# A change to a kernel

A Trainium2 kernel in raw Bass. Each change is traced through the code before it is run; then its result is given, and at the end why.

## The kernel

This version passes the check below.

~~~python
from contextlib import ExitStack
import concourse.bass as bass
from concourse import mybir
F32 = mybir.dt.float32
I32 = mybir.dt.int32
ALU = mybir.AluOpType
ACT = mybir.ActivationFunctionType
P = 128
Q = 32
F = 27
D = 128
PACK = P // Q
HF = (F - 1) // 2
SLOTS = HF + 1
NC = (SLOTS + PACK - 1) // PACK
SPARE = Q - F
R = 125
MAXC = 10
SCALARS = (2, 5, 7)
HOT = 8
EARLY = (0, 0, 2, 2, 2, 1, 1, 2)
def bottom_places():
    places, first = [], 0
    used = SLOTS % PACK
    if used:
        places.append((0, Q * (PACK - used), Q * used, NC - 1))
        first = Q * (PACK - used)
    for k in range(SLOTS):
        count = min(SPARE, D - first)
        if count > 0:
            places.append((first, count, Q * (k % PACK) + F, k // PACK))
            first += count
    assert first == D
    return places
def build_tower(nc, bottom, ids, ids_hot, tables, gathered, hot, w_bottom, w_inter, b1, w2, b2, w3, ident_in, hot_row_in, mask_in, out):
    B = bottom.shape[0]
    T = B // P
    N1 = w_inter.shape[2]
    M1 = N1 // P
    N2 = w2.shape[2]
    M2 = N2 // P
    G = len(gathered)
    H = len(hot)
    GROUPS = [list(range(f, min(f + 4, G))) for f in range(0, G, 4)]
    NG = len(GROUPS)
    NROWS = 3
    NTAB = 4
    HALF = Q // 2
    chunks = [tables[f].shape[0] // R for f in hot]
    WT = max(chunks) * D
    before = [sum(chunks[:n]) for n in range(H + 1)]
    NOV, NOS = 6, 4
    NDIST = 2
    by_vector = [(n, c) for n in range(H) for c in range(chunks[n]) if c % 8 not in SCALARS]
    by_scalar = [(n, c) for n in range(H) for c in range(chunks[n]) if c % 8 in SCALARS]
    def chunk_number(made, j):
        n, c = made[j]
        return before[n] + c
    def made_before(made, n, c=0):
        return sum(m < (n, c) for m in made)
    F32R = mybir.dt.float32r
    with ExitStack() as ctx:
        def sb(name, shape, dt=F32):
            return ctx.enter_context(nc.sbuf_tensor(name, shape, dt))
        def ps(name, shape):
            return ctx.enter_context(nc.psum_tensor(name, shape, F32))
        def sem(name):
            return ctx.enter_context(nc.semaphore(name))
        ids_sb = sb("ids_sb", [P, T, F], I32)
        rows = sb("rows", [P, NROWS, G, D])
        xt = sb("xt", [D, T, P, F])
        bot = sb("bot", [P, T, D])
        bot_t = sb("bot_t", [D, T, P])
        ident = sb("ident", [P, P])
        wb = sb("wb", [P, 2, N1])
        wbs = sb("wbs", [P, N1])
        wi = sb("wi", [P, NC, N1])
        w2_sb = sb("w2_sb", [P, M1, N2])
        w3_sb = sb("w3_sb", [P, M2])
        b1_sb = sb("b1_sb", [P, M1])
        b2_sb = sb("b2_sb", [P, M2])
        z = sb("z", [P, NC, T, P])
        h1 = sb("h1", [P, 2, M1, P])
        h2 = sb("h2", [P, 2, M2, P])
        y_sb = sb("y_sb", [1, B])
        mask = sb("mask", [P, NC], I32)
        hot_row = sb("hot_row", [P, 2, 2, MAXC])
        ids_i = sb("ids_i", [H, B], I32)
        ids_r = sb("ids_r", [H, B], F32R)
        spread = sb("spread", [H, H, P], F32R)
        tab = sb("tab", [R, NTAB, WT])
        tab_hi = sb("tab_hi", [R, 3, WT], F32R)
        tab_lo = sb("tab_lo", [R, 3, WT], F32R)
        onehot_v = sb("onehot_v", [R, NOV, B], F32R)
        onehot_s = sb("onehot_s", [R, NOS, B], F32R)
        distance = sb("distance", [R, NDIST, B])
        NTP = 2
        HM = M1 // 2
        tp = [ps(f"tp{k}", [P, 4, P]) for k in range(NTP)]
        gram = ps("gram", [P, Q, Q])
        h1_bank = [ps(f"h1_bank{k}", [P, 512]) for k in range(2)]
        h1_ps = [h1_bank[k][:, 0:HM * P].rearrange("p (m b) -> p m b", m=HM) for k in range(2)]
        h2_ps = ps("h2_ps", [P, 512])
        y_ps = ps("y_ps", [P, 512])
        ids_ps_v = [h2_ps, y_ps]
        ids_ps_s = [gram[:, k * HALF:(k + 1) * HALF, :].rearrange("p q c -> p (q c)") for k in range(2)]
        hot_ps = h1_bank
        last_h2_ps = [h2_ps[:, 0:P], tp[0][:, 0, :]]
        ids_in = sem("ids_in")
        ident_in_s = sem("ident_in")
        bot_in = sem("bot_in")
        wb_in = sem("wb_in")
        wi_in = sem("wi_in")
        w2_in = sem("w2_in")
        small_in = sem("small_in")
        row_in = [[sem(f"row_in{t}_{g}") for g in range(NG)] for t in range(T)]
        ids_hot_in = sem("ids_hot_in")
        hot_row_in_s = sem("hot_row_in_s")
        mask_in_s = sem("mask_in_s")
        tab_in = [sem(f"tab_in{k}") for k in range(NTAB)]
        ids_cast = sem("ids_cast")
        ids_v_spread = sem("ids_v_spread")
        ids_s_spread = sem("ids_s_spread")
        hi_ready = sem("hi_ready")
        lo_ready = sem("lo_ready")
        onehot_v_ready = sem("onehot_v_ready")
        onehot_s_ready = sem("onehot_s_ready")
        distance_ready = sem("distance_ready")
        onehot_used = sem("onehot_used")
        hot_copied = sem("hot_copied")
        turned = sem("turned")
        tp_copied_v = sem("tp_copied_v")
        tp_copied_s = sem("tp_copied_s")
        wbs_ready = sem("wbs_ready")
        wbs_placed = sem("wbs_placed")
        bottom_placed = sem("bottom_placed")
        z_zeroed = sem("z_zeroed")
        gram_ready = sem("gram_ready")
        far_columns = sem("far_columns")
        packed = sem("packed")
        h1_done = sem("h1_done")
        h1_v_ready = sem("h1_v_ready")
        h1_s_ready = sem("h1_s_ready")
        h2_done = sem("h2_done")
        h2_ready = sem("h2_ready")
        y_done = sem("y_done")
        y_ready = sem("y_ready")
        last_h2_done = sem("last_h2_done")
        last_h2_ready = [sem(f"last_h2_ready{m}") for m in range(M2)]
        out_done = sem("out_done")
        def bank(t, g):
            return 1 + t * NG + g
        early_before = [sum(EARLY[:n]) for n in range(H + 1)]
        EARLY_BANKS = early_before[H]
        def early(n):
            return range(early_before[n], early_before[n + 1])
        def copied_by(n):
            return (tp_copied_v, n // 2 + 1) if n % 2 == 0 else (tp_copied_s, (n + 1) // 2)
        def evacuate(copy, eng, n):
            eng.wait_ge(turned, n + 1)
            if n == 0:
                return copy(bot_t[:, :, :], tp[0][:, 0:T, :])
            t, g = (n - 1) // NG, (n - 1) % NG
            fs = GROUPS[g]
            src = tp[n % NTP][:, 0:len(fs), :].rearrange("d f b -> d b f")
            return copy(xt[:, t, :, fs[0]:fs[-1] + 1], src)
        def pack_operands(t, s, g, first):
            n = len(range(g, SLOTS, PACK))
            src = gram[Q * s:Q * s + F, :, first + g:first + g + PACK * (n - 1) + 1:PACK].rearrange("i q c -> i c q")
            return z[Q * g:Q * g + F, 0:n, t, Q * s:Q * s + Q], src, n
        block = ctx.enter_context(nc.Block())
        @block.sync
        def _(sp):
            sp.dma_start(ids_sb[:, :, :], ids.rearrange("(t p) f -> p t f", p=P)).then_inc(ids_in, 16)
            def load_table(n):
                src = tables[hot[n]].rearrange("(p c) d -> p (c d)", c=chunks[n])
                for p0, p1 in ((0, R // 16 * 16), (R // 16 * 16, R)):
                    sp.dma_start(tab[p0:p1, n % NTAB, 0:chunks[n] * D], src[p0:p1, :]).then_inc(tab_in[n % NTAB], 16)
            sp.dma_start(ids_i[:, :], ids_hot).then_inc(ids_hot_in, 16)
            sp.dma_start(ident[:, :], ident_in).then_inc(ident_in_s, 16)
            load_table(0)
            sp.dma_start(hot_row[:, :, :, :], hot_row_in).then_inc(hot_row_in_s, 16)
            for n in range(1, min(NTAB, H)):
                load_table(n)
            sp.dma_start(bot[:, :, :], bottom.rearrange("(t p) d -> p t d", p=P)).then_inc(bot_in, 16)
            sp.dma_start(wb[:, :, :], w_bottom).then_inc(wb_in, 16)
            for n in range(NTAB, H):
                sp.wait_ge(hi_ready, n - NTAB + 1)
                sp.wait_ge(lo_ready, n - NTAB + 1)
                load_table(n)
            sp.dma_start(wi[:, :, :], w_inter).then_inc(wi_in, 16)
            sp.dma_start(mask[:, :], mask_in).then_inc(mask_in_s, 16)
            sp.wait_ge(z_zeroed, 1)
            sp.wait_ge(*copied_by(0))
            for row, count, p, c in bottom_places():
                sp.dma_start(z[p:p + count, c, :, :], bot_t[row:row + count, :, :]).then_inc(bottom_placed, 16)
            sp.wait_ge(wi_in, 16)
            sp.wait_ge(wbs_ready, 1)
            for row, count, p, c in bottom_places():
                sp.dma_start(wi[p:p + count, c, :], wbs[row:row + count, :]).then_inc(wbs_placed, 16)
            sp.dma_start(b1_sb[:, :], b1).then_inc(small_in, 16)
            sp.dma_start(b2_sb[:, :], b2).then_inc(small_in, 16)
            sp.dma_start(w3_sb[:, :], w3).then_inc(small_in, 16)
            sp.dma_start(w2_sb[:, :, :], w2).then_inc(w2_in, 16)
            sp.wait_ge(y_ready, T)
            sp.dma_start(out.rearrange("b o -> o b"), y_sb[:, :]).then_inc(out_done, 16)
            sp.wait_ge(out_done, 16)
        @block.gpsimd
        def _(pool):
            pool.wait_ge(ids_in, 16)
            for t in range(T):
                for g, fs in enumerate(GROUPS):
                    if t >= NROWS:
                        pool.wait_ge(turned, bank(t - NROWS, g) + 1)
                    for k in fs:
                        f = gathered[k]
                        pool.indirect_dma_start(
                            rows[:, t % NROWS, k, :], None, tables[f],
                            bass.IndirectOffsetOnAxis(ap=ids_sb[:, t, f:f + 1], axis=0),
                        ).then_inc(row_in[t][g], 16)
        @block.tensor
        def _(pe):
            def spread_ids(n):
                if n == 0:
                    pe.wait_ge(ids_cast, 2)
                if n >= 2:
                    pe.wait_ge(onehot_v_ready, made_before(by_vector, n - 1))
                    pe.wait_ge(onehot_s_ready, made_before(by_scalar, n - 1))
                pe.matmul(ids_ps_v[n % 2][0:R, :], spread[:, n, 0:R], ids_r[:, :], start=True,
                          stop=True).then_inc(ids_v_spread, 1)
                pe.matmul(ids_ps_s[n % 2][0:R, :], spread[:, n, 0:R], ids_r[:, :],
                          start=True,
                          stop=True).then_inc(ids_s_spread, 1)
            def turn_bank(n):
                if n >= NTP:
                    pe.wait_ge(*copied_by(n - NTP))
                if n == 0:
                    pe.wait_ge(ident_in_s, 16)
                    pe.wait_ge(bot_in, 16)
                    sources = [bot[:, t, :] for t in range(T)]
                else:
                    t, g = (n - 1) // NG, (n - 1) % NG
                    pe.wait_ge(row_in[t][g], 16 * len(GROUPS[g]))
                    sources = [rows[:, t % NROWS, f, :] for f in GROUPS[g]]
                for k, source in enumerate(sources):
                    last = pe.transpose(tp[n % NTP][:, k, :], source, ident[:, :])
                last.then_inc(turned, 1)
            for n in range(min(2, H)):
                spread_ids(n)
            for n in range(H):
                pe.wait_ge(hi_ready, n + 1)
                if n >= 2:
                    pe.wait_ge(hot_copied, n - 1)
                for c in range(chunks[n]):
                    if (n, c) in by_vector:
                        j = by_vector.index((n, c))
                        pe.wait_ge(onehot_v_ready, j + 1)
                        onehot = onehot_v[:, j % NOV, :]
                    else:
                        j = by_scalar.index((n, c))
                        pe.wait_ge(onehot_s_ready, j + 1)
                        onehot = onehot_s[:, j % NOS, :]
                    cols = slice(c * D, (c + 1) * D)
                    pe.matmul(hot_ps[n % 2][:, :], tab_hi[:, n % 3, cols], onehot, start=(c == 0), stop=False)
                    if c == 0:
                        pe.wait_ge(lo_ready, n + 1)
                    pe.matmul(hot_ps[n % 2][:, :], tab_lo[:, n % 3, cols], onehot,
                              start=False, stop=(c == chunks[n] - 1)).then_inc(onehot_used, 1)
                    for k, b in enumerate(early(n)):
                        if c == 2 + 3 * k:
                            turn_bank(b)
                if n + 2 < H:
                    spread_ids(n + 2)
            def turn(t, groups):
                for g in groups:
                    if bank(t, g) >= EARLY_BANKS:
                        turn_bank(bank(t, g))
            def grams(t):
                pe.wait_ge(*copied_by(bank(t, NG - 1)))
                pe.wait_ge(*copied_by(bank(t, NG - 2)))
                if t == 0:
                    pe.wait_ge(hot_copied, H)
                    pe.wait_ge(onehot_s_ready, len(by_scalar))
                if t >= 1:
                    pe.wait_ge(packed, PACK * t)
                for pair in (range(0, PACK // 2), range(PACK // 2, PACK)):
                    for q in range(Q):
                        for s in pair:
                            x = xt[:, t, Q * s + q, :]
                            last = pe.matmul(gram[Q * s:Q * s + F, q, 0:F], x, x, start=True, stop=True)
                    last.then_inc(gram_ready, 1)
            def layer1(t, m):
                if m == 0:
                    if t == 0:
                        pe.wait_ge(wbs_placed, 16 * len(bottom_places()))
                        pe.wait_ge(bottom_placed, 16 * len(bottom_places()))
                    pe.wait_ge(packed, PACK * (t + 1))
                if t >= 1 and m % HM == 0:
                    pe.wait_ge(h1_s_ready if m == 0 else h1_v_ready, t)
                psum, cols = h1_ps[m // HM][:, m % HM, :], slice(m * P, (m + 1) * P)
                for c in range(NC):
                    last = pe.matmul(psum, wi[:, c, cols], z[:, c, t, :], start=(c == 0), stop=(c == NC - 1))
                if m % HM == HM - 1:
                    last.then_inc(h1_done, 1)
            def layer2(t):
                if t == 0:
                    pe.wait_ge(w2_in, 16)
                pe.wait_ge(h1_s_ready, t + 1)
                pe.wait_ge(h1_v_ready, t + 1)
                if t == 0:
                    pe.wait_ge(onehot_v_ready, len(by_vector))
                if t >= 1:
                    pe.wait_ge(h2_ready, t)
                for m in range(M2):
                    for c in range(M1):
                        last = pe.matmul(h2_ps[:, m * P:(m + 1) * P], w2_sb[:, c, m * P:(m + 1) * P],
                                         h1[:, t % 2, c, :], start=(c == 0), stop=(c == M1 - 1))
                last.then_inc(h2_done, 1)
            def layer3(t):
                if t == 0:
                    pe.wait_ge(small_in, 48)
                pe.wait_ge(h2_ready, t + 1)
                if t >= 1:
                    pe.wait_ge(y_ready, t)
                for m in range(M2):
                    last = pe.matmul(y_ps[0:1, 0:P], w3_sb[:, m:m + 1], h2[:, t % 2, m, :],
                                     start=(m == 0), stop=(m == M2 - 1))
                last.then_inc(y_done, 1)
            for t in range(T):
                turn(t, [0, 1])
                if t >= 1:
                    layer1(t - 1, 0)
                turn(t, [2])
                if t >= 1:
                    layer1(t - 1, 1)
                turn(t, [3])
                if t >= 1:
                    for m in range(HM, M1):
                        layer1(t - 1, m)
                if t >= 2:
                    layer3(t - 2)
                turn(t, range(4, NG))
                grams(t)
                if t >= 1:
                    layer2(t - 1)
            layer3(T - 2)
            t = T - 1
            for m in range(M1):
                layer1(t, m)
            pe.wait_ge(h2_ready, t)
            for c in range(M1):
                if c % HM == 0:
                    pe.wait_ge(h1_s_ready if c == 0 else h1_v_ready, T)
                for m in range(M2):
                    last = pe.matmul(last_h2_ps[m], w2_sb[:, c, m * P:(m + 1) * P], h1[:, t % 2, c, :],
                                     start=(c == 0), stop=(c == M1 - 1))
                    if c == M1 - 1:
                        last.then_inc(last_h2_done, 1)
            pe.wait_ge(y_ready, t)
            for m in range(M2):
                pe.wait_ge(last_h2_ready[m], 1)
                last = pe.matmul(y_ps[0:1, 0:P], w3_sb[:, m:m + 1], h2[:, t % 2, m, :],
                                 start=(m == 0), stop=(m == M2 - 1))
            last.then_inc(y_done, 1)
        @block.vector
        def _(dve):
            dve.wait_ge(ids_hot_in, 16)
            dve.tensor_copy(ids_r[:, :], ids_i[:, :]).then_inc(ids_cast, 1)
            dve.memset(z[0:Q * (SLOTS % PACK), NC - 1, :, :], 0.0).then_inc(z_zeroed, 1)
            def split_low(n):
                dve.wait_ge(hi_ready, n + 1)
                if n >= 3:
                    dve.wait_ge(onehot_used, before[n - 2])
                w = chunks[n] * D
                dve.tensor_tensor(tab_lo[:, n % 3, 0:w], tab[:, n % NTAB, 0:w], tab_hi[:, n % 3, 0:w].bitcast(F32),
                                  ALU.subtract).then_inc(lo_ready, 1)
            def move_banks(banks):
                for n in banks:
                    if n % 2 == 0:
                        evacuate(dve.tensor_copy, dve, n).then_inc(tp_copied_v, 1)
            dve.wait_ge(hot_row_in_s, 16)
            for n in range(H):
                dve.wait_ge(ids_v_spread, n + 1)
                for c in range(chunks[n]):
                    if n == 0 and c == 1:
                        split_low(0)
                    if n + 1 < H and c == chunks[n] // 2:
                        split_low(n + 1)
                    if (n, c) not in by_vector:
                        continue
                    j = by_vector.index((n, c))
                    if j >= NOV:
                        dve.wait_ge(onehot_used, chunk_number(by_vector, j - NOV) + 1)
                    dve.tensor_scalar(onehot_v[:, j % NOV, :], ids_ps_v[n % 2][0:R, :],
                                      hot_row[0:R, 0, int(chunks[n] != MAXC), c:c + 1], None,
                                      ALU.is_equal).then_inc(onehot_v_ready, 1)
                move_banks(early(n))
                if n == H - 3:
                    dve.wait_ge(wb_in, 16)
                    dve.tensor_tensor(wbs[:, :], wb[:, 0, :], wb[:, 1, :], ALU.add).then_inc(wbs_ready, 1)
            def move(t, groups):
                move_banks([bank(t, g) for g in groups if bank(t, g) >= EARLY_BANKS])
            def near_columns(t):
                if t == 0:
                    dve.wait_ge(mask_in_s, 16)
                for s in range(PACK):
                    dve.wait_ge(far_columns, PACK * t + s + 1)
                    for g in range(PACK):
                        cells, columns, n = pack_operands(t, s, g, 0)
                        where = mask[Q * g:Q * g + F, 0:n].unsqueeze(2).broadcast_to([F, n, Q])
                        last = dve.copy_predicated(cells, where, columns)
                    last.then_inc(packed, 1)
            def hidden1(t):
                if t == 0:
                    dve.wait_ge(small_in, 48)
                dve.wait_ge(h1_done, 2 * t + 2)
                if t >= 2:
                    dve.wait_ge(h2_done, t - 1)
                for k in range(HM):
                    last = dve.tensor_scalar(h1[:, t % 2, HM + k, :], h1_ps[1][:, k, :], b1_sb[:, HM + k:HM + k + 1],
                                             0.0, ALU.add, ALU.max)
                last.then_inc(h1_v_ready, 1)
            def hidden2(t):
                dve.wait_ge(h2_done, t + 1)
                if t >= 2:
                    dve.wait_ge(y_done, t - 1)
                for m in range(M2):
                    last = dve.tensor_scalar(h2[:, t % 2, m, :], h2_ps[:, m * P:(m + 1) * P],
                                             b2_sb[:, m:m + 1], 0.0, ALU.add, ALU.max)
                last.then_inc(h2_ready, 1)
            def output(t):
                dve.wait_ge(y_done, t + 1)
                dve.tensor_copy(y_sb[0:1, t * P:(t + 1) * P], y_ps[0:1, 0:P]).then_inc(y_ready, 1)
            for t in range(T):
                move(t, [0, 1, 2, 3])
                if t >= 1:
                    hidden1(t - 1)
                if t >= 2:
                    output(t - 2)
                move(t, range(4, NG))
                near_columns(t)
                if t >= 1:
                    hidden2(t - 1)
            output(T - 2)
            hidden1(T - 1)
            dve.wait_ge(last_h2_done, 2)
            dve.wait_ge(y_done, T - 2)
            dve.tensor_scalar(h2[:, (T - 1) % 2, 1, :], last_h2_ps[1], b2_sb[:, 1:2], 0.0,
                              ALU.add, ALU.max).then_inc(last_h2_ready[1], 1)
            output(T - 1)
        @block.scalar
        def _(act):
            def split_high(n):
                act.wait_ge(tab_in[n % NTAB], 32 * (n // NTAB + 1))
                if n >= 3:
                    act.wait_ge(onehot_used, before[n - 2])
                w = chunks[n] * D
                act.copy(tab_hi[:, n % 3, 0:w], tab[:, n % NTAB, 0:w]).then_inc(hi_ready, 1)
            act.wait_ge(ident_in_s, 16)
            act.copy(spread[:, :, :], ident[0:H, 0:H].unsqueeze(2).broadcast_to([H, H, P])).then_inc(ids_cast, 1)
            def onehots(n):
                if n == 0:
                    act.wait_ge(hot_row_in_s, 16)
                act.wait_ge(ids_s_spread, n + 1)
                of_table = range(made_before(by_scalar, n), made_before(by_scalar, n + 1))
                for some in [of_table[k:k + 2] for k in range(0, len(of_table), 2)]:
                    for j in some:
                        c = by_scalar[j][1]
                        if j >= NDIST:
                            act.wait_ge(onehot_s_ready, j - NDIST + 1)
                        act.activation(distance[:, j % NDIST, :], ids_ps_s[n % 2][0:R, :], ACT.Abs,
                                       bias=hot_row[0:R, 1, int(chunks[n] != MAXC), c:c + 1]).then_inc(distance_ready, 1)
                    for j in some:
                        act.wait_ge(distance_ready, j + 1)
                        if j >= NOS:
                            act.wait_ge(onehot_used, chunk_number(by_scalar, j - NOS) + 1)
                        act.activation(onehot_s[:, j % NOS, :], distance[:, j % NDIST, :], ACT.Relu,
                                       bias=1.0, scale=-1.0).then_inc(onehot_s_ready, 1)
            def move_banks(banks):
                for n in banks:
                    if n % 2 == 1:
                        evacuate(act.copy, act, n).then_inc(tp_copied_s, 1)
            for n in range(min(2, H)):
                split_high(n)
            onehots(0)
            for n in range(H):
                if n + 1 < H:
                    onehots(n + 1)
                if n + 2 < H:
                    split_high(n + 2)
                move_banks(early(n))
                act.wait_ge(onehot_used, before[n + 1])
                act.copy(xt[:, :, :, G + n], hot_ps[n % 2][:, :].rearrange("d (t b) -> d t b", t=T)).then_inc(hot_copied, 1)
            def move(t, groups):
                move_banks([bank(t, g) for g in groups if bank(t, g) >= EARLY_BANKS])
            def all_far_columns(t):
                if t == 0:
                    act.wait_ge(z_zeroed, 1)
                for s in range(PACK):
                    act.wait_ge(gram_ready, 2 * t + s // (PACK // 2) + 1)
                    for g in range(PACK):
                        cells, columns, _ = pack_operands(t, s, g, HF)
                        last = act.copy(cells, columns)
                    last.then_inc(far_columns, 1)
            def hidden1(t):
                if t == 0:
                    act.wait_ge(small_in, 48)
                act.wait_ge(h1_done, 2 * t + 1)
                if t >= 2:
                    act.wait_ge(h2_done, t - 1)
                for k in range(HM):
                    last = act.activation(h1[:, t % 2, k, :], h1_ps[0][:, k, :], ACT.Relu, bias=b1_sb[:, k:k + 1])
                last.then_inc(h1_s_ready, 1)
            for t in range(T):
                move(t, [0, 1, 2])
                if t >= 1:
                    hidden1(t - 1)
                move(t, range(3, NG))
                all_far_columns(t)
            hidden1(T - 1)
            act.wait_ge(last_h2_done, 1)
            act.wait_ge(y_done, T - 2)
            act.activation(h2[:, (T - 1) % 2, 0, :], last_h2_ps[0], ACT.Relu,
                           bias=b2_sb[:, 0:1]).then_inc(last_h2_ready[0], 1)
def kernel(**inputs):
    import numpy as np
    import concourse.bacc as bacc
    from concourse.bass_utils import run_bass_kernel_spmd
    nc = bacc.Bacc("TRN2", target_bir_lowering=False, num_devices=1)
    w1 = np.asarray(inputs["W_top1"])
    n1 = w1.shape[1]
    tables = [np.asarray(inputs[f"tbl_{f}"]) for f in range(F)]
    hot = sorted(sorted(range(F), key=lambda f: (tables[f].shape[0], f))[:HOT])
    gathered = [f for f in range(F) if f not in hot]
    order = gathered + hot
    w_inter = np.zeros((P, NC, n1), w1.dtype)
    mask = np.zeros((P, NC), np.int32)
    for k in range(SLOTS):
        for r in range(F):
            far = k <= r < k + HF
            mask[Q * (k % PACK) + r, k // PACK] = not far
            if far or (k < SLOTS - 1 and r != k + HF):
                i, j = order[r], order[k + HF if far else k]
                i, j = max(i, j), min(i, j)
                w_inter[Q * (k % PACK) + r, k // PACK] = w1[D + i * (i - 1) // 2 + j]
    c, p = np.arange(MAXC), np.arange(P)[:, None]
    hot_row = np.stack([p * MAXC + c, p * 8 + c], axis=1)
    hot_row = np.stack([hot_row, -hot_row], axis=1).astype(np.float32)
    w_bottom = np.ascontiguousarray(np.stack([w1[:D], w1[-D:]], axis=1))
    def columns(a):
        a = np.asarray(a)
        return np.ascontiguousarray(a.reshape((a.shape[0] // P, P) + a.shape[1:]).swapaxes(0, 1))
    arrays = {
        "bottom": np.asarray(inputs["r_bottom_mlp_out"]), "ids": np.asarray(inputs["ids"]),
        "w_bottom": w_bottom, "w_inter": w_inter, "b1": columns(inputs["b_top1"]),
        "w2": columns(inputs["W_top2"]), "b2": columns(inputs["b_top2"]),
        "w3": columns(np.asarray(inputs["W_top3"])[:, 0]), "ident": np.eye(P, dtype=np.float32),
    }
    arrays["ids_hot"] = np.ascontiguousarray(arrays["ids"].T[hot])
    arrays["hot_row"] = hot_row
    arrays["mask"] = mask
    for f in range(F):
        arrays[f"tbl_{f}"] = tables[f]
    ap = {k: nc.dram_tensor(k + "_dram", a.shape, mybir.dt.from_np(a.dtype), kind="ExternalInput").ap() for k, a in arrays.items()}
    out = nc.dram_tensor("y_dram", (arrays["bottom"].shape[0], 1), F32, kind="ExternalOutput").ap()
    build_tower(nc, ap["bottom"], ap["ids"], ap["ids_hot"], [ap[f"tbl_{f}"] for f in range(F)], gathered, hot,
                ap["w_bottom"], ap["w_inter"],
                ap["b1"], ap["w2"], ap["b2"], ap["w3"], ap["ident"], ap["hot_row"], ap["mask"], out)
    r = run_bass_kernel_spmd(nc, [{k + "_dram": a for k, a in arrays.items()}], core_ids=[0])
    return r.results[0]["y_dram"]
~~~

## The check

Each version is built for the chip and then run in the instruction-level simulator with its race detector on. The run must end, and the outputs must be finite and agree with the reference within bounds. A version can fail by a data race, a semaphore race, a deadlock, NaN or inf, wrong values, a read of memory that it has not written, or a refusal by the build. The simulator fills memory that was never written with NaN and refuses most reads of bytes that still belong to an earlier tile.

## Change 1, to the kernel above

~~~diff
--- before.py
+++ after.py
@@ -17,8 +17,8 @@
 R = 125
 MAXC = 10
 SCALARS = (2, 5, 7)
-HOT = 8
-EARLY = (0, 0, 2, 2, 2, 1, 1, 2)
+HOT = 9
+EARLY = (0, 0, 2, 2, 2, 1, 1, 1, 2)
 def bottom_places():
     places, first = [], 0
     used = SLOTS % PACK
@@ -44,7 +44,7 @@
     GROUPS = [list(range(f, min(f + 4, G))) for f in range(0, G, 4)]
     NG = len(GROUPS)
     NROWS = 3
-    NTAB = 4
+    NTAB = 3
     HALF = Q // 2
     chunks = [tables[f].shape[0] // R for f in hot]
     WT = max(chunks) * D
@@ -150,6 +150,9 @@
         out_done = sem("out_done")
         def bank(t, g):
             return 1 + t * NG + g
+        AHEAD = [{}, {0: bank(2, 0), 1: bank(2, 1), 3: bank(2, 2)}, {0: bank(3, 0), 2: bank(3, 1)},
+                 {0: bank(3, 2), 2: bank(3, 3)}]
+        AHEAD_BANKS = [n for banks in AHEAD for n in banks.values()]
         early_before = [sum(EARLY[:n]) for n in range(H + 1)]
         EARLY_BANKS = early_before[H]
         def early(n):
@@ -273,7 +276,7 @@
                     spread_ids(n + 2)
             def turn(t, groups):
                 for g in groups:
-                    if bank(t, g) >= EARLY_BANKS:
+                    if bank(t, g) >= EARLY_BANKS and bank(t, g) not in AHEAD_BANKS:
                         turn_bank(bank(t, g))
             def grams(t):
                 pe.wait_ge(*copied_by(bank(t, NG - 1)))
@@ -281,9 +284,9 @@
                 if t == 0:
                     pe.wait_ge(hot_copied, H)
                     pe.wait_ge(onehot_s_ready, len(by_scalar))
-                if t >= 1:
-                    pe.wait_ge(packed, PACK * t)
                 for pair in (range(0, PACK // 2), range(PACK // 2, PACK)):
+                    if t >= 1:
+                        pe.wait_ge(packed, PACK * (t - 1) + pair[-1] + 1)
                     for q in range(Q):
                         for s in pair:
                             x = xt[:, t, Q * s + q, :]
@@ -326,23 +329,23 @@
                     last = pe.matmul(y_ps[0:1, 0:P], w3_sb[:, m:m + 1], h2[:, t % 2, m, :],
                                      start=(m == 0), stop=(m == M2 - 1))
                 last.then_inc(y_done, 1)
-            for t in range(T):
-                turn(t, [0, 1])
-                if t >= 1:
-                    layer1(t - 1, 0)
-                turn(t, [2])
-                if t >= 1:
-                    layer1(t - 1, 1)
-                turn(t, [3])
-                if t >= 1:
-                    for m in range(HM, M1):
-                        layer1(t - 1, m)
+            turn(0, range(NG))
+            turn(1, range(NG))
+            grams(0)
+            for t in range(1, T):
+                if t < T - 1:
+                    grams(t)
+                for m in range(M1):
+                    layer1(t - 1, m)
+                    if m in AHEAD[t]:
+                        turn_bank(AHEAD[t][m])
+                layer2(t - 1)
                 if t >= 2:
                     layer3(t - 2)
-                turn(t, range(4, NG))
-                grams(t)
-                if t >= 1:
-                    layer2(t - 1)
+                if t + 1 < T - 1:
+                    turn(t + 1, range(NG))
+            turn(T - 1, range(NG))
+            grams(T - 1)
             layer3(T - 2)
             t = T - 1
             for m in range(M1):
@@ -399,7 +402,8 @@
                     dve.wait_ge(wb_in, 16)
                     dve.tensor_tensor(wbs[:, :], wb[:, 0, :], wb[:, 1, :], ALU.add).then_inc(wbs_ready, 1)
             def move(t, groups):
-                move_banks([bank(t, g) for g in groups if bank(t, g) >= EARLY_BANKS])
+                move_banks([bank(t, g) for g in groups
+                            if bank(t, g) >= EARLY_BANKS and bank(t, g) not in AHEAD_BANKS])
             def near_columns(t):
                 if t == 0:
                     dve.wait_ge(mask_in_s, 16)
@@ -431,16 +435,21 @@
             def output(t):
                 dve.wait_ge(y_done, t + 1)
                 dve.tensor_copy(y_sb[0:1, t * P:(t + 1) * P], y_ps[0:1, 0:P]).then_inc(y_ready, 1)
-            for t in range(T):
-                move(t, [0, 1, 2, 3])
-                if t >= 1:
-                    hidden1(t - 1)
+            move(0, range(NG))
+            move(1, range(NG))
+            near_columns(0)
+            for t in range(1, T):
+                if t < T - 1:
+                    near_columns(t)
+                move_banks(AHEAD[t].values())
+                hidden1(t - 1)
+                hidden2(t - 1)
                 if t >= 2:
                     output(t - 2)
-                move(t, range(4, NG))
-                near_columns(t)
-                if t >= 1:
-                    hidden2(t - 1)
+                if t + 1 < T - 1:
+                    move(t + 1, range(NG))
+            move(T - 1, range(NG))
+            near_columns(T - 1)
             output(T - 2)
             hidden1(T - 1)
             dve.wait_ge(last_h2_done, 2)
@@ -492,7 +501,8 @@
                 act.wait_ge(onehot_used, before[n + 1])
                 act.copy(xt[:, :, :, G + n], hot_ps[n % 2][:, :].rearrange("d (t b) -> d t b", t=T)).then_inc(hot_copied, 1)
             def move(t, groups):
-                move_banks([bank(t, g) for g in groups if bank(t, g) >= EARLY_BANKS])
+                move_banks([bank(t, g) for g in groups
+                            if bank(t, g) >= EARLY_BANKS and bank(t, g) not in AHEAD_BANKS])
             def all_far_columns(t):
                 if t == 0:
                     act.wait_ge(z_zeroed, 1)
@@ -511,12 +521,19 @@
                 for k in range(HM):
                     last = act.activation(h1[:, t % 2, k, :], h1_ps[0][:, k, :], ACT.Relu, bias=b1_sb[:, k:k + 1])
                 last.then_inc(h1_s_ready, 1)
-            for t in range(T):
-                move(t, [0, 1, 2])
-                if t >= 1:
-                    hidden1(t - 1)
-                move(t, range(3, NG))
-                all_far_columns(t)
+            move(0, range(NG))
+            move(1, range(NG))
+            all_far_columns(0)
+            for t in range(1, T):
+                if t < T - 1:
+                    all_far_columns(t)
+                move_banks(n for m, n in AHEAD[t].items() if m < HM)
+                hidden1(t - 1)
+                move_banks(n for m, n in AHEAD[t].items() if m >= HM)
+                if t + 1 < T - 1:
+                    move(t + 1, range(NG))
+            move(T - 1, range(NG))
+            all_far_columns(T - 1)
             hidden1(T - 1)
             act.wait_ge(last_h2_done, 1)
             act.wait_ge(y_done, T - 2)
~~~

### Trace

1. The diff, in order.
 - `HOT` 8→9; `EARLY` gets nine entries, sum 11.
 - `NTAB` 4→3: `tab` slots, `tab_in` semaphores, SP reload waits.
 - `AHEAD` and `AHEAD_BANKS`: banks turned inside layer 1.
 - PE `turn` skips those banks.
 - `grams`: one `packed` wait becomes one per pair of quadrants of `gram`.
 - PE main loop reordered.
 - DVE `move` filter and main loop: `near_columns`, `hidden1`, `hidden2`, `output`.
 - ACT `move` filter and main loop.

2. Shapes. `hot_ps` is 512 wide and receives B columns, and `xt` splits it by T, so B=512 and T=4. G = 27-9 = 18, groups of 4,4,4,4,2, NG=5. `bank(t,g)=1+5t+g`: t=0 has 1..5, t=1 has 6..10, t=2 has 11..15, t=3 has 16..20. The old loop's `layer1` calls 0, 1, then `range(HM, M1)` give HM=2, M1=4. `EARLY_BANKS`=11, so banks 0..10 are early. `AHEAD` is {0:11,1:12,3:13}, {0:16,2:17}, {0:18,2:19}. Left for `turn`: 14, 15 and 20.

3. Does the ninth hot table fit `hot_row`? It indexes c below MAXC=10 with stride 10 or 8. Table sizes come from the reference program, whose lines are not printed. The host sorts tables, `order`, `w_inter` and `ids_hot` by the same `hot`, so feature numbering follows: gathered 0..17, hot at `G+n`=18..26. `spread` and `ids_r` take 9 partitions, and both `ident[0:H,0:H]` and the DMA fill all nine. The printed lines show no mismatch.

4. Space. `tab` loses one slot of WT·4 = 5120 bytes at ten chunks, `rows` loses 3·128·4 = 1536, `spread` gains 512. Use falls. PSUM is unchanged: 2+2+2+1+1 = 8 banks.

5. Table reuse with three slots. Load n waits `hi_ready >= n-2` and `lo_ready >= n-2`. Load 3 waits 1 and 1, so table 0 has been read by both. Load 8 waits 6 and 6, so table 5 in slot 2 is finished. ACT waits `32*(n//NTAB+1)`: 32, 64 and 96 on slot 2 for n=2,5,8. The two DMAs of table n+3 cannot raise `tab_in` before table n's split has passed its wait, so partial counts cannot mix. The Trainium skill warns about a semaphore shared by DMAs in flight; here the full total of both halves is demanded.

6. Can the smaller ring deadlock? ACT in hot trip n does `split_high(n+2)`, needing load n+2, which needs `hi_ready >= n` and `lo_ready >= n`. ACT has issued splits through n+1. `split_low(n-1)` is in DVE trip n-2, ahead of anything that needs the new split. At n=1: load 3 needs `split_low(0)`, issued by DVE at c=1 of trip 0. At n=6: load 8 needs `split_low(5)`, in DVE trip 4. No cycle. `wb` is loaded before the waiting loads, so DVE's wbs at n=6 can run.

7. Early banks: n=2: 0,1; n=3: 2,3; n=4: 4,5; n=5: 6; n=6: 7; n=7: 8; n=8: 9,10. Turning 9 in table 8 needs 7, copied by ACT in trip 6; turning 10 needs 8, copied by DVE in trip 7. Two banks use c=2 and c=5. ACT makes `onehots(n+1)` before its moves; with three scalar chunks and NOS=4 its last needs chunk 5 of table n used, and that matmul is before the turn at c=5. No cycle.

8. Order of turns on PE: 0..10, `grams(0)`, `grams(1)`, 11, 12, 13 in `layer1(0)`, `layer2(0)`, 14, 15, `grams(2)`, 16, 17 in `layer1(1)`, then 18, 19 in `layer1(2)`, then 20, `grams(3)`. `turned` equals n+1 at each. DVE copies 12, 14, 16, 18, 20; ACT copies 11, 13, 15, 17, 19. Each `copied_by` count matches: bank 12 is v≥7, bank 15 is s≥8, bank 20 is v≥11.

9. Deadlock test for the new interleave. Turning 13 needs 11, which ACT copies after `all_far_columns(1)`, fed by `grams(1)` already issued, and before `hidden1(0)`. ACT's `hidden1(0)` wants `h1_done >= 1`, given after m=1, before turn 13. ACT copies 13 afterwards, and turn 15 awaits it. DVE copies 12 before `hidden1(0)`; `layer2(0)` comes after both. Turn 17 needs 15, from ACT's trip 1. Turn 20 needs 18, copied at the start of DVE's trip 3. No cycle.

10. Is `gram` overwritten too soon? For t=1 pair 0 waits `packed >= 2`, pair 1 waits 4; for t=2: 6, 8; t=3: 10, 12. Each `near_columns` s waits the matching `far_columns`, so count 2 means both engines finished quadrants 0 and 1. PE may now write quadrants 0,1 while quadrants 2,3 are read in the same banks. The Trainium skill's PSUM page says different quadrants of one bank may be accessed together, and clears bits per bank × quadrant. Partitions 32s..32s+26 stay within a quadrant. This closes.

11. Are `xt` operands complete? `grams(2)` waits banks 15 and 14; DVE and ACT copy in FIFO order, so 11..13 are included. `grams(3)` waits 20 and 19. Hot features are covered by `hot_copied >= 9`. `rows` slot 0 for t=3 waits on `turned` of t=0.

12. Layer buffers. `layer1(t,0)` and `layer1(t,2)` wait `h1_s_ready`, `h1_v_ready` ≥ t; the first use waits `hot_copied` through `grams(0)`. `hidden1(2)` waits `h2_done >= 1`. `layer2(t)` waits `h2_ready >= t`; DVE's `hidden2(t)` follows `hidden1(t)`. `layer3(0)` in trip 2 writes `y_ps` after `layer2(0)` demanded every vector one-hot. `layer3(1)` needs `y_ready >= 1`: `output(0)` is in DVE trip 2. `hidden2(2)` needs `y_done >= 1`. The reordered `output` calls cause no cycle.

13. Tail. `layer3(2)` needs `h2_ready >= 3` and `y_ready >= 2`, both in DVE trip 3. DVE does `near_columns(3)`, then `output(2)`. The last h2 uses `tp[0]`, whose bank 20 was awaited by `grams(3)`. The h2 slot 1 rewrite waits `y_done >= 2`, after `layer3(1)`. `y_ready` reaches 4.

14. Weighing. The riskiest new access is the write to `gram` quadrants 0,1 with quadrants 2,3 still being read, closed by `packed >= PACK*(t-1)+pair[-1]+1`. The remaining doubt is the unprinted size of the ninth table. The forecast is a pass.

Verdict before the run: it passes the check (chance of passing: 86 in 100).

### Result

The version passed the check.

## Why change 1 passed

A near version deadlocked:

~~~text
DeadlockException: Deadlock detected!
simulate(): machine quiescent with 29 timeline(s) still parked — deadlock:
  core 0 I-1021: parked on SemWait { wait: SyncWait { sync_type: semaphore, id: 145, ant_name: Some("tp_copied_s"), wait_mode: sem_ge_imm, wait_value: Some(8), wait_reg: None }, receive_overhead_ns: 12 }
  core 0 I-127: parked on SemWait { wait: SyncWait { sync_type: semaphore, id: 159, ant_name: Some("y_ready"), wait_mode: sem_ge_imm, wait_value: Some(4), wait_reg: None }, receive_overhead_ns: 0 }
[cut]
~~~

From that version to this one:

~~~diff
--- before.py
+++ after.py
@@ -151,6 +151,6 @@
         def bank(t, g):
             return 1 + t * NG + g
-        AHEAD = [{}, {1: bank(2, 0), 3: bank(2, 1), 7: bank(2, 2)}, {1: bank(3, 0), 5: bank(3, 1)},
-                 {1: bank(3, 2), 5: bank(3, 3)}]
+        AHEAD = [{}, {0: bank(2, 0), 1: bank(2, 1), 3: bank(2, 2)}, {0: bank(3, 0), 2: bank(3, 1)},
+                 {0: bank(3, 2), 2: bank(3, 3)}]
         AHEAD_BANKS = [n for banks in AHEAD for n in banks.values()]
         early_before = [sum(EARLY[:n]) for n in range(H + 1)]
~~~

Every bank listed in `AHEAD` is skipped by `turn`, so its only turn is in the PE loop `for m in range(M1)` under `if m in AHEAD[t]`. The place most easily broken is a key that `m` never takes.

The passing kernel's old calls `layer1(t - 1, 0)`, `layer1(t - 1, 1)` and `range(HM, M1)` cover every m exactly once only with HM=2, hence M1=4. The keys 0, 1, 3 and 0, 2 are all below 4, so banks 11, 12, 13, 16, 17, 18 and 19 are each turned once, in order.

The near version used keys 7 and 5, so banks 13, 17 and 19 would never be turned. Traced by hand: `turned` is 13 after bank 12. The turn of bank 14 raises it to 14, which meets ACT's wait for bank 13, so ACT copies stale data and `tp_copied_s` becomes 7. Bank 15 raises `turned` to 15, but ACT waits for 16. `grams(2)` then waits `copied_by(15)`, that is `tp_copied_s` >= 8. This matches I-1021; I-127 is likely SP's final `y_ready` wait for T=4.

The rule comes from the code: each bank that is waited for must be turned by PE in number order.

The trace in hindsight. Steps 8 and 9 decided it. Step 8 runs the PE order from 0 to 20 with no gap and finds `turned` equal to n+1 at each, which is exactly what the near version breaks. It rests on M1=4 from step 2, a sound inference from the old loop. The trace never states that a key at or above M1 would drop a bank, but its enumeration closes that risk. Step 3 rests on left-out table sizes, and step 7's three scalar chunks need those sizes too. The pass settles both for this input. Step 10's overlap in different quadrants of a bank is supported by the Trainium skill's PSUM page; a chip run is not run.

To carry over. When work is moved from a general loop into a table keyed by another loop's index, check that every key is reached by that loop, and that the counting semaphore still rises once per item in the order its waiters assume.
